# A change to a kernel

A Trainium2 kernel in Tile for eight cores. Each change is traced through the code before it is run; then its result is given, and at the end why.

## The inputs

From the reference program:

~~~python
kernel_name = 'mk_prb_d1_jaxref_r8_8ea115'
_drawn_inputs = setup_float32
def setup_float32(seed: int=0):
    np.random.seed(seed)
    _w = jnp.asarray
    def _L0_attn_setup():
        import jax, jax.numpy as jnp
        import numpy as np
        N_EMBD = 128
        N_HEAD = 16
        HEAD_DIM = N_EMBD // N_HEAD
        LATENT_DIM = N_EMBD // 2
        B, T = (4, 256)
        key = jax.random.key(0)
        ks = jax.random.split(key, 5)
        def init(k, fan_in, fan_out):
            bound = 1.0 / np.sqrt(fan_in)
            return jax.random.uniform(k, (fan_in, fan_out), jnp.float32, -bound, bound)
        return {'x': jax.random.normal(ks[0], (B, T, N_EMBD), jnp.float32), 'Wc_down': init(ks[1], N_EMBD, LATENT_DIM), 'Wq_up': init(ks[2], LATENT_DIM, N_EMBD), 'Wkv_up': init(ks[3], LATENT_DIM, 2 * HEAD_DIM), 'Wc_proj': init(ks[4], N_EMBD, N_EMBD)}
    _L0_attn_in = _L0_attn_setup()
    def _L0_ffn_setup():
        import jax, jax.numpy as jnp
        import numpy as np
        B, S, D, F, E, NS, K = (2, 128, 128, 512, 8, 8, 2)
        FS = F // NS
        key = jax.random.key(0)
        ks = jax.random.split(key, 8)
        scale = 0.02
        return {'hidden_states': jax.random.normal(ks[0], (B, S, D), jnp.float32), 'gate_W': jax.random.normal(ks[1], (E, D), jnp.float32) * scale, 'w1_e': jax.random.normal(ks[2], (E, D, F), jnp.float32) * scale, 'w3_e': jax.random.normal(ks[3], (E, D, F), jnp.float32) * scale, 'w2_e': jax.random.normal(ks[4], (E, F, D), jnp.float32) * scale, 'w1_s': jax.random.normal(ks[5], (NS, D, FS), jnp.float32) * scale, 'w3_s': jax.random.normal(ks[6], (NS, D, FS), jnp.float32) * scale, 'w2_s': jax.random.normal(ks[7], (NS, FS, D), jnp.float32) * scale}
    _L0_ffn_in = _L0_ffn_setup()
    _d = {'L0_attn_x': _L0_attn_in['x'], 'L0_attn_Wc_down': _L0_attn_in['Wc_down'], 'L0_attn_Wq_up': _L0_attn_in['Wq_up'], 'L0_attn_Wkv_up': _L0_attn_in['Wkv_up'], 'L0_attn_Wc_proj': _L0_attn_in['Wc_proj'], 'L0_ffn_gate_W': _L0_ffn_in['gate_W'], 'L0_ffn_w1_e': _L0_ffn_in['w1_e'], 'L0_ffn_w3_e': _L0_ffn_in['w3_e'], 'L0_ffn_w2_e': _L0_ffn_in['w2_e'], 'L0_ffn_w1_s': _L0_ffn_in['w1_s'], 'L0_ffn_w3_s': _L0_ffn_in['w3_s'], 'L0_ffn_w2_s': _L0_ffn_in['w2_s']}
    _x0 = _d['L0_attn_x']
    _d['L0_attn_x'] = jax.random.normal(jax.random.fold_in(jax.random.key(0), 1), (8, 512, 128), dtype=_x0.dtype)
    del _x0
    return _d
def setup_float32(seed=0):
    import zlib
    import numpy as np
    out = dict(_drawn_inputs(seed))
    spreads = {}
    factors = {'L0_attn_Wc_down': 2.803,
     'L0_attn_Wq_up': 8.0,
     'L0_attn_Wkv_up': 2.872,
     'L0_attn_Wc_proj': 2.883,
     'L0_ffn_gate_W': 8.0,
     'L0_ffn_w1_e': 8.0,
     'L0_ffn_w3_e': 8.0,
     'L0_ffn_w2_e': 8.0,
     'L0_ffn_w1_s': 8.0,
     'L0_ffn_w3_s': 8.0,
     'L0_ffn_w2_s': 8.0}
    for name, (base, spread) in spreads.items():
        noise = np.random.default_rng([zlib.crc32(name.encode()), seed]).standard_normal(out[name].shape)
        drawn = base * np.exp(spread * noise) if base else spread * noise
        out[name] = jnp.asarray(drawn.astype(out[name].dtype))
    for name, factor in factors.items():
        out[name] = (out[name] * factor).astype(out[name].dtype)
    return out
def setup_inputs():
    return {k: jnp.asarray(v).astype(jnp.bfloat16) for k, v in setup_float32(0).items()}
~~~

## The kernel

This version passes the check below.

~~~python
import numpy as np
import ml_dtypes
import concourse.bass as bass
import concourse.tile as tile
from concourse import mybir
F32 = mybir.dt.float32
BF = mybir.dt.bfloat16
ALU = mybir.AluOpType
ACTF = mybir.ActivationFunctionType
AX = mybir.AxisListType
CAP = 64
NS = 32
SHIFT = 55.0
SCALE = float(1.0 / np.sqrt(8.0))
def input_shard_spec():
    return {"L0_attn_x": (("core_a", "core_b", "hbm"), None, None)}
def _consts():
    p = np.arange(128)
    c = {}
    c["ident"] = np.eye(128)
    c["kmask"] = (p[:, None] // 8 == np.arange(16)[None, :]).astype(np.float64)
    s = np.arange(NS)
    c["cmask"] = np.where(s[None, :] > p[:, None], -1e30, 0.0)
    c["tri"] = (p[:, None] < p[None, :]).astype(np.float64)
    c["iota"] = np.tile(np.arange(1, CAP + 1), (128, 1))
    c["kone"] = np.tile(((p % 32 == 16) | (p % 32 == 17)).astype(np.float64)[None, :], (128, 1))
    names = list(c)
    offs, o = {}, 0
    for n in names:
        offs[n] = (o, c[n].shape[1])
        o += c[n].shape[1]
    b = np.concatenate([c[n] for n in names], axis=1).astype(ml_dtypes.bfloat16)
    f = np.zeros((128, 2), np.float32)
    f[:, 0] = np.where((p % 32 >= 8) & (p % 32 < 16), -1.0, 0.0)
    f[:, 1] = 1e-5
    return b, f, offs
def kernel(tc, ins, outs):
    nc = tc.nc
    x = ins["L0_attn_x"]
    wd, wq, wkv, wp = (ins["L0_attn_" + n] for n in ("Wc_down", "Wq_up", "Wkv_up", "Wc_proj"))
    gw = ins["L0_ffn_gate_W"]
    w1, w3, w2 = (ins["L0_ffn_" + n] for n in ("w1_e", "w3_e", "w2_e"))
    w1s, w3s, w2s = (ins["L0_ffn_" + n] for n in ("w1_s", "w3_s", "w2_s"))
    out = outs[0]
    cb, cf, offs = _consts()
    cb_d = nc.inline_tensor(cb, name="cb")
    cf_d = nc.inline_tensor(cf, name="cf")
    from contextlib import ExitStack
    es = ExitStack()
    with es:
        cp = es.enter_context(tc.sbuf_pool(name="cp", bufs=1))
        wk = es.enter_context(tc.sbuf_pool(name="wk", bufs=2))
        pp = es.enter_context(tc.sbuf_pool(name="pp", bufs=3))
        ps = es.enter_context(tc.psum_pool(name="ps", bufs=4))
        def m(shape=(128, 512), dt=F32):
            return ps.tile(list(shape), dt, tag="m", name="m")
        def big(shape):
            return ps.tile(list(shape), F32, tag="s2", name="s2", bufs=2)
        x_sb = cp.tile([128, 4, 128], BF, name="x_sb")
        nc.sync.dma_start(out=x_sb[:], in_=x[0].rearrange("(p i) d -> p i d", i=4))
        cbs = cp.tile([128, cb.shape[1]], BF, name="cbs")
        nc.sync.dma_start(out=cbs[:], in_=cb_d[:, :])
        wd_sb = cp.tile([128, 64], BF, name="wd_sb")
        nc.sync.dma_start(out=wd_sb[:], in_=wd[:, :])
        C = {n: cbs[:, o:o + w] for n, (o, w) in offs.items()}
        cfs = cp.tile([128, 2], F32, name="cfs")
        nc.sync.dma_start(out=cfs[:], in_=cf_d[:, :])
        wqkv = cp.tile([64, 144], BF, name="wqkv")
        nc.scalar.dma_start(out=wqkv[:, 0:128], in_=wq[:, :])
        nc.scalar.dma_start(out=wqkv[:, 128:144], in_=wkv[:, :])
        gw_sb = cp.tile([8, 128], BF, name="gw_sb")
        w1s_sb = cp.tile([128, 8, 64], BF, name="w1s_sb")
        w3s_sb = cp.tile([128, 8, 64], BF, name="w3s_sb")
        nc.sync.dma_start(out=w1s_sb[:], in_=w1s.rearrange("n d f -> d n f"))
        nc.sync.dma_start(out=w3s_sb[:], in_=w3s.rearrange("n d f -> d n f"))
        nc.sync.dma_start(out=gw_sb[:], in_=gw[:, :])
        w2s_sb = cp.tile([128, 4, 128], BF, name="w2s_sb")
        nc.sync.dma_start(out=w2s_sb[:], in_=w2s.rearrange("n f d -> (n f) d").rearrange("(p o) d -> p o d", o=4))
        wp_sb = cp.tile([128, 128], BF, name="wp_sb")
        nc.sync.dma_start(out=wp_sb[:], in_=wp[:, :])
        w1_sb = cp.tile([128, 8, 512], BF, name="w1_sb")
        w3_sb = cp.tile([128, 8, 512], BF, name="w3_sb")
        w2_sb = cp.tile([128, 8, 4, 128], BF, name="w2_sb")
        for q in range(4):
            e0, e1 = 2 * q, 2 * q + 2
            nc.sync.dma_start(out=w1_sb[:, e0:e1, :], in_=w1[e0:e1].rearrange("e d f -> d e f"))
            nc.sync.dma_start(out=w3_sb[:, e0:e1, :], in_=w3[e0:e1].rearrange("e d f -> d e f"))
        for q in range(4):
            e0, e1 = 2 * q, 2 * q + 2
            nc.sync.dma_start(out=w2_sb[:, e0:e1, :, :], in_=w2[e0:e1].rearrange("e (p o) d -> p e o d", o=4))
        eps = cp.tile([128, 1], F32, name="eps")
        nc.gpsimd.memset(eps[:], 1e-5)
        scr = cp.tile([128, 2], F32, name="scr")
        nc.vector.memset(scr[:], 1.0)
        nc.scalar.activation(out=scr[:, 0:1], in_=scr[:, 1:2], func=ACTF.Sqrt)
        dummy = cp.tile([128, 512], BF, name="dummy")
        nc.vector.memset(dummy[:], 0.0)
        ones = cp.tile([128, 128], BF, name="ones")
        nc.gpsimd.memset(ones[:], 1.0)
        one = cp.tile([1, 512], BF, name="one")
        nc.vector.memset(one[:], 1.0)
        warm = m()
        for _ in range(9):
            nc.tensor.matmul(warm[:], lhsT=dummy[:, 0:128], rhs=dummy[:], start=True, stop=True)
        negm = cp.tile([128, 4, 16, 32], BF, name="negm")
        nc.gpsimd.memset(negm[:], 0.0)
        nc.gpsimd.memset(negm[:, :, :, 17], -198.0)
        wqst = cp.tile([128, 2, 4, 4, 32], BF, name="wqst")
        nc.vector.memset(wqst[:], 0.0)
        wkst = cp.tile([128, 2, 4, 32], BF, name="wkst")
        nc.vector.memset(wkst[:], 0.0)
        kpad = cp.tile([128, 4, 512], BF, name="kpad")
        nc.gpsimd.memset(kpad[:], 0.0)
        va = cp.tile([128, 4, 9], BF, name="va")
        nc.gpsimd.memset(va[:], 1.0)
        st = cp.tile([128, 4, 6], F32, name="st")
        mv = cp.tile([128, 4, 2], F32, name="mv")
        for i in range(4):
            nc.vector.bn_stats(out=st[:, i, :], in_=x_sb[:, i, :])
        for i in range(4):
            nc.vector.bn_aggr(out=mv[:, i, :], in_=st[:, i, :])
        rstd = cp.tile([128, 4], F32, name="rstd")
        std = cp.tile([128, 4], F32, name="std")
        nc.scalar.activation(out=std[:], in_=mv[:, :, 1], func=ACTF.Sqrt, bias=eps[:], scale=1.0)
        nc.vector.reciprocal(rstd[:], std[:])
        def warmup(n, w=512):
            for _ in range(n):
                nc.tensor.matmul(warm[:, 0:w], lhsT=dummy[:, 0:128], rhs=dummy[:, 0:w], start=True, stop=True)
        def fill(n):
            f = big((128, 2, 512))[:, 0, :]
            for _ in range(n):
                nc.tensor.matmul(f, lhsT=dummy[:, 0:128], rhs=dummy[:], start=True, stop=True)
        wdT_ps = m((64, 128), BF)
        nc.tensor.transpose(wdT_ps[:], wd_sb[:], C["ident"])
        wdT = cp.tile([64, 128], BF, name="wdT")
        nc.scalar.copy(wdT[:], wdT_ps[:])
        warmup(4, 256)
        xnb = cp.tile([128, 4, 128], BF, name="xnb")
        xh = cp.tile([128, 512], BF, name="xh")
        xhp = xh[:].rearrange("c (p i) -> c i p", i=4)
        xts = []
        for ii in range(2):
            xt_ps = m((128, 2, 128), BF)
            xts.append(xt_ps)
            for i in (2 * ii, 2 * ii + 1):
                nc.vector.tensor_scalar(xnb[:, i, :], x_sb[:, i, :], mv[:, i, 0:1], rstd[:, i:i + 1], op0=ALU.subtract, op1=ALU.mult)
                nc.tensor.transpose(xt_ps[:, i % 2, :], xnb[:, i, :], C["ident"])
        warmup(2, 256)
        wf_ps = m((128, 144))
        nc.tensor.matmul(wf_ps[:], lhsT=wdT[:], rhs=wqkv[:], start=True, stop=True)
        wf = cp.tile([128, 2, 144], BF, name="wf")
        nc.scalar.copy(wf[:, 0, :], wf_ps[:])
        wkrep = cp.tile([128, 16, 8], BF, name="wkrep")
        nc.scalar.copy(wkrep[:], wf[:, 0, None, 128:136].to_broadcast([128, 16, 8]))
        for ii in range(2):
            nc.scalar.copy(xhp[:, 2 * ii:2 * ii + 2, :], xts[ii][:])
        q_ps = m()
        nc.tensor.matmul(q_ps[:], lhsT=wf[:, 0, 0:128], rhs=xh[:], start=True, stop=True)
        kr_ps = m((128, NS))
        nc.tensor.matmul(kr_ps[:], lhsT=wkrep[:].rearrange("l h d -> l (h d)"), rhs=xh[:, 0:NS], start=True, stop=True)
        qt = cp.tile([128, 512], BF, name="qt")
        nc.scalar.copy(qt[:], q_ps[:])
        kbd = cp.tile([128, 16, NS], BF, name="kbd")
        nc.vector.tensor_tensor(kbd[:], C["kmask"][:, :, None].to_broadcast([128, 16, NS]),
                                kr_ps[:, None, :].to_broadcast([128, 16, NS]), op=ALU.mult)
        qa = cp.tile([128, 4, 512], BF, name="qa")
        kk = cp.tile([128, 512], BF, name="kk")
        nc.vector.tensor_tensor(wf[:, 1, :], wf_ps[:], wf[:, 0, :], op=ALU.subtract)
        for z in range(2):
            for r in range(2):
                nc.vector.tensor_copy(wkst[:, z, :, 8 * r:8 * r + 8], wf[:, z, None, 128:136].to_broadcast([128, 4, 8]))
                nc.gpsimd.tensor_copy(wqst[:, z, :, :, 8 * r:8 * r + 8], wf[:, z, 0:128].rearrange("l (g j d) -> l g j d", g=4, j=4))
        warmup(3)
        def sample(g):
            sm = m((128, 4, 4, NS))
            for i in range(4):
                nc.tensor.matmul(sm[:, i, :, :], lhsT=qt[:, i * 128:(i + 1) * 128], rhs=kbd[:, 4 * g:4 * g + 4, :], start=True, stop=(i > 0))
                if i == 0:
                    nc.tensor.matmul(sm[:, 0, :, :], lhsT=C["ident"], rhs=C["cmask"][:, None, :].to_broadcast([128, 4, NS]), start=False, stop=True)
            nc.vector.tensor_reduce(out=negm[:, :, 4 * g:4 * g + 4, 16], in_=sm[:], axis=AX.X, op=ALU.max, negate=True)
        def stack(g):
            qg = m()
            for z in range(2):
                nc.tensor.matmul(qg[:], lhsT=wqst[:, z, g, :, :].rearrange("l j c -> l (j c)"), rhs=xh[:], start=(z == 0), stop=False)
            for i in range(4):
                nc.tensor.matmul(qg[:, i * 128:(i + 1) * 128], lhsT=negm[:, i, 4 * g:4 * g + 4, :].rearrange("p j c -> p (j c)"),
                                 rhs=C["ident"], start=False, stop=(i == 3))
            (nc.scalar.copy if g == 0 else nc.vector.tensor_copy)(qa[:, g, :], qg[:])
        sample(0)
        k_ps = big((128, 2, 512))[:, 0, :]
        for z in range(2):
            nc.tensor.matmul(k_ps, lhsT=wkst[:, z, :, :].rearrange("l j c -> l (j c)"), rhs=xh[:], start=(z == 0), stop=False)
        nc.tensor.matmul(k_ps, lhsT=C["kone"][0:1, :], rhs=one[:], start=False, stop=True)
        kh = cp.tile([128, 512], BF, name="kh")
        nc.scalar.copy(kh[:], k_ps)
        nc.scalar.activation(out=scr[:, 0:1], in_=kh[:, 0:1], func=ACTF.Exp)
        warmup(2)
        stack(0)
        nc.vector.scalar_tensor_tensor(kk[:], kh[:], cfs[:, 0:1], k_ps, op0=ALU.mult, op1=ALU.add)
        for j in range(4):
            r = slice(32 * j, 32 * j + 32)
            nc.vector.tensor_copy(kpad[r, j, :], kk[r, :])
        hs = cp.tile([128, 4, 512], BF, name="hs")
        w1f = w1s_sb[:].rearrange("d n f -> d (n f)").rearrange("d (p o) -> d p o", o=4)
        w3f = w3s_sb[:].rearrange("d n f -> d (n f)").rearrange("d (p o) -> d p o", o=4)
        def shared():
            for o in range(4):
                gp, up_ = m(), m()
                nc.tensor.matmul(gp[:], lhsT=w1f[:, :, o], rhs=xh[:], start=True, stop=True)
                nc.tensor.matmul(up_[:], lhsT=w3f[:, :, o], rhs=xh[:], start=True, stop=True)
                th = wk.tile([128, 512], BF, tag="sg", name="sg", bufs=3)
                nc.scalar.activation(out=th[:], in_=gp[:], func=ACTF.Tanh, scale=0.5)
                t = wk.tile([128, 512], BF, tag="st", name="st")
                nc.vector.scalar_tensor_tensor(t[:], th[:], 1.0, gp[:], op0=ALU.add, op1=ALU.mult)
                nc.vector.scalar_tensor_tensor(hs[:, o, :], t[:], 0.03125, up_[:], op0=ALU.mult, op1=ALU.mult)
                yield
        yt = cp.tile([128, 4, 128], BF, name="yt")
        rla = cp.tile([128, 4, 4, 4], F32, name="rla")
        probs = {}
        def scores(g):
            pa, pb = [], []
            probs[g] = (pa, pb, [])
            def score(dst, j, b, t0):
                n = dst.shape[-1]
                nc.tensor.matmul(dst, lhsT=kpad[:, j, b * 128:(b + 1) * 128], rhs=qa[:, g, t0:t0 + n], start=True, stop=True)
            for jp in range(2):
                for kind in range(2):
                    s2 = big((128, 2, 512))
                    for jj in range(2):
                        j = 2 * jp + jj
                        if kind == 0:
                            score(s2[:, jj, :], j, 0, 0)
                        else:
                            score(s2[:, jj, 0:384], j, 1, 128)
                            score(s2[:, jj, 384:512], j, 3, 384)
                    p = pp.tile([128, 2, 512], BF, tag="pa%d" % kind, name="p", bufs=6)
                    nc.scalar.activation(out=p[:], in_=s2[:], func=ACTF.Exp, scale=SCALE)
                    for a in ((0,) if kind == 0 else (0, 384)):
                        nc.gpsimd.affine_select(out=p[:, :, a:a + 128], in_=p[:, :, a:a + 128], compare_op=ALU.is_ge, fill=0.0, base=0,
                                                pattern=[[0, 2], [1, 128]], channel_multiplier=-1)
                    (pa if kind == 0 else pb).append(p)
                    yield
            s2 = big((128, 4, 256))
            for j in range(4):
                score(s2[:, j, :], j, 2, 256)
            pc = pp.tile([128, 4, 256], BF, tag="pc", name="pc", bufs=3)
            nc.scalar.activation(out=pc[:], in_=s2[:], func=ACTF.Exp, scale=SCALE)
            nc.gpsimd.affine_select(out=pc[:, :, 0:128], in_=pc[:, :, 0:128], compare_op=ALU.is_ge, fill=0.0, base=0,
                                    pattern=[[0, 4], [1, 128]], channel_multiplier=-1)
            probs[g][2].append(pc)
            yield
        def attend(g):
            pa, pb, pcs = probs.pop(g)
            y = m((128, 4, 4, 9))
            for j in range(4):
                A, B = pa[j // 2][:, j % 2, :], pb[j // 2][:, j % 2, :]
                for i in range(4):
                    for b in range(i + 1):
                        if b == 0:
                            w = A[:, i * 128:(i + 1) * 128]
                        elif b == 1:
                            w = B[:, (i - 1) * 128:i * 128]
                        elif b == 2:
                            w = pcs[0][:, j, (i - 2) * 128:(i - 1) * 128]
                        else:
                            w = B[:, 384:512]
                        nc.tensor.matmul(y[:, i, j, :], lhsT=w, rhs=va[:, b, :], start=(b == 0), stop=(b == i))
                yield
            rl = rla[:, g, :, :]
            nc.vector.reciprocal(rl, y[:, :, :, 8])
            flg = fl[:, 16 * g:16 * g + 16].rearrange("p (i j) -> p i j", i=4)
            nc.vector.tensor_scalar(flg, rl, 1e34, None, op0=ALU.is_gt)
            nc.vector.scalar_tensor_tensor(flg, rl, 1e-36, flg, op0=ALU.is_lt, op1=ALU.add)
            yield
            nc.vector.tensor_tensor(yt[:, :, 32 * g:32 * g + 32].rearrange("p i (j d) -> p i j d", j=4), y[:, :, :, 0:8],
                                    rla[:, g, :, :, None].to_broadcast([128, 4, 4, 8]), op=ALU.mult)
        h = cp.tile([128, 8, 2, 4, 128], BF, name="h")
        obs = cp.tile([128, 4, 4, 128], BF, name="obs")
        w1v = w1_sb[:].rearrange("d e (p o) -> d e p o", o=4)
        w3v = w3_sb[:].rearrange("d e (p o) -> d e p o", o=4)
        fl = cp.tile([128, 96], BF, name="fl")
        fli = cp.tile([1, 1], mybir.dt.int32, name="fli")
        def unit(e, hf, silu, tag="m"):
            rhs = xg[:, e, 2 * hf:2 * hf + 2, :].rearrange("p i c -> p (i c)")
            if tag == "s":
                gu = big((128, 2, 4, 128))
                gu = (gu[:, 0, :, :], gu[:, 1, :, :])
            else:
                gu = (m((128, 4, 128))[:], m((128, 4, 128))[:])
            for k, w in enumerate((w1v, w3v)):
                for o in range(4):
                    nc.tensor.matmul(gu[k][:, o, :], lhsT=w[:, e, :, o], rhs=rhs, start=True, stop=True)
            sg = wk.tile([128, 4, 128], BF, tag="sg", name="sg", bufs=3)
            hd = h[:, e, hf, :, :]
            nc.scalar.activation(out=sg[:], in_=gu[0], func=ACTF.Silu if silu else ACTF.Tanh, scale=1.0 if silu else 0.5)
            yield
            if silu:
                nc.vector.scalar_tensor_tensor(hd, sg[:], 2.0, gu[1], op0=ALU.mult, op1=ALU.mult)
            else:
                t = wk.tile([128, 4, 128], BF, tag="st", name="st")
                nc.vector.scalar_tensor_tensor(t[:], sg[:], 1.0, gu[0], op0=ALU.add, op1=ALU.mult)
                yield
                nc.vector.tensor_tensor(hd, t[:], gu[1], op=ALU.mult)
        def split(n):
            e = n - 4
            w = (w1f, w3f) if n < 4 else (w1v, w3v)
            def mm(k):
                b = m()
                if n < 4:
                    nc.tensor.matmul(b[:], lhsT=w[k][:, :, n], rhs=xh[:], start=True, stop=True)
                else:
                    for o in range(4):
                        nc.tensor.matmul(b[:, o * 128:(o + 1) * 128], lhsT=w[k][:, e, :, o], rhs=xg[:, e, 0:2, :].rearrange("p i c -> p (i c)"), start=True, stop=True)
                return b
            g = mm(0)
            th = wk.tile([128, 512], BF, tag="sg", name="sg", bufs=3)
            nc.scalar.activation(out=th[:], in_=g[:], func=ACTF.Tanh, scale=0.5)
            yield
            u = mm(1)
            t = wk.tile([128, 512], BF, tag="st", name="st")
            nc.vector.scalar_tensor_tensor(t[:], th[:], 1.0, g[:], op0=ALU.add, op1=ALU.mult)
            yield
            if n < 4:
                nc.vector.scalar_tensor_tensor(hs[:, n, :], t[:], 0.03125, u[:], op0=ALU.mult, op1=ALU.mult)
            else:
                nc.vector.tensor_tensor(h[:, e, 0, :, :], t[:].rearrange("p (o c) -> p o c", o=4), u[:].rearrange("p (o c) -> p o c", o=4), op=ALU.mult)
        def down(hf, q0, q1):
            o_ps = m((128, 2, 2, 128))
            for q in range(q0, q1):
                for i in range(2):
                    for o in range(4):
                        for z in range(2):
                            e = 2 * q + z
                            nc.tensor.matmul(o_ps[64 * z:64 * z + 64, q - q0, i, :], lhsT=h[:, e, hf, o, 64 * i:64 * i + 64], rhs=w2_sb[:, e, o, :], start=(o == 0), stop=(o == 3))
            i0 = 2 * hf
            nc.vector.tensor_tensor(obs[:, q0:q1, i0:i0 + 2, :], o_ps[:, 0:q1 - q0, :, :], gsl[:, q0:q1, i0:i0 + 2, None].to_broadcast([128, q1 - q0, 2, 128]), op=ALU.mult)
        def mix(*its):
            its = list(its)
            while its:
                its = [it for it in its if next(it, "end") != "end"]
        from itertools import chain
        gates = cp.tile([128, 4, 8], BF, name="gates")
        disp = cp.tile([128, 4, 8, CAP], BF, name="disp")
        xg = cp.tile([128, 8, 4, CAP], BF, name="xg")
        cmb = cp.tile([128, 4, 4, 128], BF, name="cmb")
        pos = cp.tile([128, 4, 8], BF, name="pos")
        def route():
            xrT_ps = m((128, 512), BF)
            for i in range(4):
                nc.tensor.transpose(xrT_ps[:, i * 128:(i + 1) * 128], x_sb[:, i, :], C["ident"])
            xrT = cp.tile([128, 512], BF, name="xrT")
            nc.vector.tensor_copy(xrT[:], xrT_ps[:])
            gt_ps = m((128, 8), BF)
            nc.tensor.transpose(gt_ps[:], gw_sb[:], C["ident"][0:8, 0:8])
            gwt = cp.tile([128, 8], BF, name="gwt")
            nc.vector.tensor_copy(gwt[:], gt_ps[:])
            lg_ps = m((128, 5, 8))
            for i in range(4):
                nc.tensor.matmul(lg_ps[:, i, :], lhsT=xrT[:, i * 128:(i + 1) * 128], rhs=gwt[:], start=True, stop=True)
            nc.tensor.matmul(lg_ps[:, 4, :], lhsT=ones[:], rhs=gwt[:], start=True, stop=True)
            gs = cp.tile([128, 4, 8], F32, name="gs")
            nc.vector.tensor_tensor(gs[:], mv[:, :, 0:1].to_broadcast([128, 4, 8]), lg_ps[:, None, 4, :].to_broadcast([128, 4, 8]), op=ALU.mult)
            lg = cp.tile([128, 4, 8], F32, name="lg")
            nc.vector.tensor_tensor(lg[:], lg_ps[:, 0:4, :], gs[:], op=ALU.subtract)
            nc.vector.tensor_tensor(lg[:], lg[:], rstd[:, :, None].to_broadcast([128, 4, 8]), op=ALU.mult)
            top = cp.tile([128, 4, 8], F32, name="top")
            for i in range(4):
                nc.vector.max(out=top[:, i, :], in_=lg[:, i, :])
            sel = cp.tile([128, 4, 8], BF, name="sel")
            nc.vector.tensor_tensor(sel[:], lg[:], top[:, :, 1:2].to_broadcast([128, 4, 8]), op=ALU.is_ge)
            pos_ps = m((128, 4, 8))
            nc.tensor.matmul(pos_ps[:].rearrange("p i e -> p (i e)"), lhsT=C["tri"], rhs=sel[:].rearrange("p i e -> p (i e)"), start=True, stop=True)
            nc.vector.scalar_tensor_tensor(pos[:], pos_ps[:], 1.0, sel[:], op0=ALU.add, op1=ALU.mult)
            ex = cp.tile([128, 4, 8], F32, name="ex")
            nc.vector.tensor_tensor(ex[:], lg[:], top[:, :, 0:1].to_broadcast([128, 4, 8]), op=ALU.subtract)
            nc.scalar.activation(out=ex[:], in_=ex[:], func=ACTF.Exp)
            sume = cp.tile([128, 4], F32, name="sume")
            nc.vector.tensor_reduce(out=sume[:], in_=ex[:], axis=AX.X, op=ALU.add)
            nc.vector.reciprocal(sume[:], sume[:])
            nc.vector.scalar_tensor_tensor(ex[:], ex[:], 0.25, sel[:], op0=ALU.mult, op1=ALU.mult)
            nc.vector.tensor_tensor(gates[:], ex[:], sume[:, :, None].to_broadcast([128, 4, 8]), op=ALU.mult)
        def values():
            v_ps = m((128, 4, 8))
            for i in range(4):
                for z in range(2):
                    nc.tensor.matmul(v_ps[:, i, :], lhsT=xh[:, i * 128:(i + 1) * 128], rhs=wf[:, z, 136:144], start=(z == 0), stop=(z == 1))
            nc.vector.tensor_copy(va[:, :, 0:8], v_ps[:])
        def gather(i):
            nc.vector.tensor_tensor(disp[:, i, :, :], C["iota"][:, None, :].to_broadcast([128, 8, CAP]),
                                    pos[:, i, :, None].to_broadcast([128, 8, CAP]), op=ALU.is_equal)
            xg_ps = m()
            nc.tensor.matmul(xg_ps[:], lhsT=xnb[:, i, :], rhs=disp[:, i, :, :].rearrange("p e c -> p (e c)"), start=True, stop=True)
            nc.vector.tensor_copy(xg[:, :, i, :], xg_ps[:].rearrange("p (e c) -> p e c", e=8))
        gsl = cp.tile([128, 4, 4], F32, name="gsl")
        def slots():
            gs_ps = m((128, 4, 4, 2))
            for i in range(4):
                ct = m((128, 4, 128), BF)
                for q in range(4):
                    d = disp[:, i, 2 * q:2 * q + 2, :].rearrange("p e c -> p (e c)")
                    nc.tensor.transpose(ct[:, q, :], d, C["ident"])
                    nc.tensor.matmul(gs_ps[:, q, i, :], lhsT=d, rhs=gates[:, i, 2 * q:2 * q + 2], start=True, stop=True)
                nc.vector.tensor_copy(cmb[:, i, :, :], ct[:])
                yield
            for z in range(2):
                nc.vector.tensor_copy(gsl[64 * z:64 * z + 64, :, :], gs_ps[64 * z:64 * z + 64, :, :, z])
        s0, s1 = scores(0), scores(1)
        next(s0)
        next(s0)
        route()
        next(s0)
        next(s0)
        sample(1)
        stack(1)
        next(s0)
        next(s1)
        sample(2)
        stack(2)
        next(s1)
        values()
        next(s1)
        sample(3)
        stack(3)
        next(s1)
        gather(0)
        next(s1)
        gather(1)
        nc.vector.tensor_scalar(fl[:, 64:96], pos[:].rearrange("p i e -> p (i e)"), CAP + 0.5, None, op0=ALU.is_gt)
        def end(it):
            for _ in it:
                pass
        misc = {0: lambda: end(attend(0)), 1: lambda: gather(2), 2: lambda: gather(3), 3: lambda: end(attend(1)),
                6: lambda: end(attend(2))}
        sl = slots()
        sc = chain(scores(2), scores(3))
        prev = iter(())
        for k in range(10):
            next(sc)
            end(prev)
            if k in misc:
                misc[k]()
            if k in (4, 5):
                next(sl)
                next(sl)
            if k == 6:
                end(sl)
            if k < 6:
                prev = split(k)
                next(prev)
        es.enter_context(tc.manual_schedule(engines={mybir.EngineType.PE, mybir.EngineType.Activation, mybir.EngineType.DVE}))
        prev = split(6)
        next(prev)
        at = attend(3)
        for _ in range(4):
            next(at)
        next(at)
        next(prev)
        last = split(7)
        next(last)
        fill(1)
        f_ps = big((1, 2, 512))[:, 0, 0:96]
        nc.tensor.matmul(f_ps, lhsT=ones[:, 0:1], rhs=fl[:], start=True, stop=True)
        nc.vector.tensor_reduce(out=fli[:], in_=f_ps, axis=AX.X, op=ALU.max)
        fill(2)
        end(prev)
        end(at)
        end(last)
        bad = nc.values_load(fli[0:1, 0:1], min_val=0, max_val=256)
        with tc.If(bad > 0, preferred_fallthrough_block=False):
            cm = cp.tile([128, 896], BF, name="cm")
            nc.gpsimd.memset(cm[:], 0.0)
            nc.gpsimd.affine_select(out=cm[:], in_=cm[:], compare_op=ALU.is_ge, fill=-1e30, base=384, pattern=[[-1, 896]], channel_multiplier=1)
            kt_ps = m((8, 512))
            for z in range(2):
                nc.tensor.matmul(kt_ps[:], lhsT=wf[:, z, 128:136], rhs=xh[:], start=(z == 0), stop=(z == 1))
            kt = cp.tile([8, 2, 512], BF, name="kt")
            nc.vector.tensor_copy(kt[:, 0, :], kt_ps[:])
            nc.vector.tensor_tensor(kt[:, 1, :], kt_ps[:], kt[:, 0, :], op=ALU.subtract)
            with tc.For_i(0, 16, 1) as hh:
                with tc.For_i(0, 4, 1) as ii:
                    qh_ps = m((8, 128))
                    for z in range(2):
                        nc.tensor.matmul(qh_ps[:], lhsT=wf[:, z, bass.ds(hh * 8, 8)], rhs=xh[:, bass.ds(ii * 128, 128)], start=(z == 0), stop=(z == 1))
                    qh = wk.tile([8, 2, 128], BF, tag="qh", name="qh")
                    nc.vector.tensor_copy(qh[:, 0, :], qh_ps[:])
                    nc.vector.tensor_tensor(qh[:, 1, :], qh_ps[:], qh[:, 0, :], op=ALU.subtract)
                    sc = m()
                    for n, (zq, zk) in enumerate(((0, 0), (0, 1), (1, 0))):
                        nc.tensor.matmul(sc[:], lhsT=qh[:, zq, :], rhs=kt[:, zk, :], start=(n == 0), stop=False)
                    nc.tensor.matmul(sc[:], lhsT=C["ident"], rhs=cm[:, bass.ds(384 - ii * 128, 512)], start=False, stop=True)
                    mx = wk.tile([128, 2], F32, tag="mx", name="mx")
                    nc.vector.tensor_reduce(out=mx[:, 0:1], in_=sc[:], axis=AX.X, op=ALU.max)
                    nc.vector.tensor_scalar(mx[:, 1:2], mx[:, 0:1], -SCALE, None, op0=ALU.mult)
                    pr_ = wk.tile([128, 512], BF, tag="pr", name="pr")
                    nc.scalar.activation(out=pr_[:], in_=sc[:], func=ACTF.Exp, scale=SCALE, bias=mx[:, 1:2])
                    pt_ps = m((128, 512), BF)
                    for b in range(4):
                        nc.tensor.transpose(pt_ps[:, b * 128:(b + 1) * 128], pr_[:, b * 128:(b + 1) * 128], C["ident"])
                    pt = wk.tile([128, 512], BF, tag="pt", name="pt")
                    nc.vector.tensor_copy(pt[:], pt_ps[:])
                    ys = m((128, 9))
                    for b in range(4):
                        nc.tensor.matmul(ys[:], lhsT=pt[:, b * 128:(b + 1) * 128], rhs=va[:, b, :], start=(b == 0), stop=(b == 3))
                    nc.vector.reciprocal(mx[:, 0:1], ys[:, 8:9])
                    nc.vector.tensor_tensor(yt[:, bass.ds(ii, 1), bass.ds(hh * 8, 8)].rearrange("p x d -> p (x d)"), ys[:, 0:8], mx[:, 0:1].to_broadcast([128, 8]), op=ALU.mult)
            rt = cp.tile([128, 4, 128], F32, name="rt")
            nc.vector.memset(rt[:], 0.0)
            with tc.For_i(0, 8, 1) as ee:
                hx = wk.tile([128, 4, 512], BF, tag="hx", name="hx", bufs=1)
                with tc.For_i(0, 4, 1) as oo:
                    gx, ux = m(), m()
                    nc.tensor.matmul(gx[:], lhsT=w1v[:, bass.ds(ee, 1), :, bass.ds(oo, 1)].rearrange("d x p y -> d (x p y)"), rhs=xh[:], start=True, stop=True)
                    nc.tensor.matmul(ux[:], lhsT=w3v[:, bass.ds(ee, 1), :, bass.ds(oo, 1)].rearrange("d x p y -> d (x p y)"), rhs=xh[:], start=True, stop=True)
                    sx = wk.tile([128, 512], BF, tag="sg", name="sg", bufs=3)
                    nc.scalar.activation(out=sx[:], in_=gx[:], func=ACTF.Silu)
                    nc.vector.scalar_tensor_tensor(hx[:, bass.ds(oo, 1), :].rearrange("f x t -> f (x t)"), sx[:], 2.0, ux[:], op0=ALU.mult, op1=ALU.mult)
                hxv = hx[:].rearrange("f o (p i) -> f o p i", i=4)
                with tc.For_i(0, 4, 1) as ii:
                    ox = m((128, 1, 128))
                    for o in range(4):
                        nc.tensor.matmul(ox[:, 0, :], lhsT=hxv[:, o, :, bass.ds(ii, 1)].rearrange("f p x -> f (p x)"), rhs=w2_sb[:, bass.ds(ee, 1), o, :].rearrange("f x d -> f (x d)"), start=(o == 0), stop=(o == 3))
                    tx = wk.tile([128, 1, 128], F32, tag="tx", name="tx", bufs=1)
                    nc.vector.tensor_tensor(tx[:], ox[:], gates[:, bass.ds(ii, 1), bass.ds(ee, 1)].to_broadcast([128, 1, 128]), op=ALU.mult)
                    nc.vector.tensor_tensor(rt[:, bass.ds(ii, 1), :], rt[:, bass.ds(ii, 1), :], tx[:], op=ALU.add)
            nc.vector.tensor_tensor(x_sb[:], x_sb[:], rt[:], op=ALU.add)
            nc.vector.memset(cmb[:], 0.0)
        yT = cp.tile([128, 512], BF, name="yT")
        def turn():
            yT_ps = m((128, 512), BF)
            for i in range(4):
                nc.tensor.transpose(yT_ps[:, i * 128:(i + 1) * 128], yt[:, i, :], C["ident"])
            nc.vector.tensor_copy(yT[:], yT_ps[:])
        yTv = yT[:].rearrange("c (p i) -> c p i", i=4)
        hsv = hs[:].rearrange("f o (p i) -> f o p i", i=4)
        mine = [cp.tile([128, 2, 128], BF, name="mine%d" % z) for z in range(2)]
        every = [cp.tile([128, 8, 256], BF, name="every%d" % z) for z in range(2)]
        outv = out.rearrange("r (p i) d -> p r i d", i=4)
        fins = {}
        def base(z):
            fin = fins[z] = m((128, 2, 128))
            for i in (2 * z, 2 * z + 1):
                f = fin[:, i % 2, :]
                nc.tensor.matmul(f, lhsT=C["ident"], rhs=x_sb[:, i, :], start=(i % 2 == 0), stop=False)
                for o in range(4):
                    nc.tensor.matmul(f, lhsT=hsv[:, o, :, i], rhs=w2s_sb[:, o, :], start=False, stop=False)
                nc.tensor.matmul(f, lhsT=yTv[:, :, i], rhs=wp_sb[:], start=False, stop=False)
        def combine(z, qs):
            for q in qs:
                for i in (2 * z, 2 * z + 1):
                    nc.tensor.matmul(fins[z][:, i % 2, :], lhsT=cmb[:, i, q, :], rhs=obs[:, q, i, :], start=False, stop=(i % 2 == 1 and q == 3))
        def send(z):
            nc.scalar.copy(mine[z][:], fins[z][:])
            for p0, k in (((0, 0),) if z == 0 else ((0, 1), (64, 2))):
                pr_ = slice(p0, 128 if z == 0 else p0 + 64)
                cc.remote_dma_broadcast_einops(every[z][pr_], mine[z][pr_].rearrange("p i d -> p (i d)"), remote_sem=cc.sems[k], repeat="R p f -> S p R f")
        with tc.collective(replica_groups=[list(range(8))], shared_outs=[e[:] for e in every], sems=3) as cc:
            end(unit(4, 0, True, "s"))
            end(unit(5, 0, True, "s"))
            turn()
            end(unit(6, 0, True, "m"))
            down(0, 0, 2)
            end(unit(7, 0, True, "s"))
            end(unit(0, 1, True, "s"))
            end(unit(1, 1, True, "m"))
            down(0, 2, 4)
            end(unit(2, 1, True, "s"))
            base(0)
            end(unit(3, 1, True, "s"))
            combine(0, range(4))
            send(0)
            end(unit(4, 1, True, "s"))
            end(unit(5, 1, True, "m"))
            down(1, 0, 2)
            end(unit(6, 1, True, "s"))
            end(unit(7, 1, True, "s"))
            down(1, 2, 3)
            base(1)
            combine(1, (0, 1, 2))
            down(1, 3, 4)
            combine(1, (3,))
            send(1)
            cc.wait_inc(cc.sems[0], 16, acquire=[every[0][:]])
            cc.wait_inc(cc.sems[1], 16, acquire=[every[1][0:64]])
            cc.wait_inc(cc.sems[2], 16, acquire=[every[1][64:128]])
        nc.sync.dma_start(out=outv[:, :, 0:2, :], in_=every[0][:].rearrange("p r (i d) -> p r i d", i=2))
        nc.sync.dma_start(out=outv[0:64, :, 2:4, :], in_=every[1][0:64].rearrange("p r (i d) -> p r i d", i=2))
        nc.scalar.dma_start(out=outv[64:128, :, 2:4, :], in_=every[1][64:128].rearrange("p r (i d) -> p r i d", i=2))
~~~

## The check

Each version is built for the chip and then run in the instruction-level simulator with its race detector on. The run must end, and the outputs must be finite and agree with the reference within bounds. A version can fail by a data race, a semaphore race, a deadlock, NaN or inf, wrong values, a read of memory that it has not written, or a refusal by the build. The simulator fills memory that was never written with NaN and refuses most reads of bytes that still belong to an earlier tile. Tile gives a tile its slot at its first write; tiles of one tag take their slots in the order in which the code first writes them, while other ready work may be reordered; a deadlock over slots is found when the kernel is built. The race detector takes semaphore waits and drains, with what follows from them, as order. Queue order serves between TensorE's matmuls and transposes, except in the row-tile case below; on another engine it does not order a compute instruction's write after an earlier compute instruction's read, whatever the distance. It also counts as data races, when nothing orders them, two engines on one PSUM bank and 32-partition quadrant, reads included; two matmuls from different row tiles of one tiling mode into one bank and quadrant; and two Pool instructions in which different Q7 cores both read or both write the same 16 partitions, the cores being counted from each operand's start partition. A wait on an engine's compute instruction covers its earlier compute instructions. Most reads of SBUF or PSUM bytes last written under another tensor's name are refused, padding included.

## Change 1, to the kernel above

~~~diff
--- before.py
+++ after.py
@@ -429,6 +429,14 @@
         def end(it):
             for _ in it:
                 pass
+        fins = {}
+        hsv = hs[:].rearrange("f o (p i) -> f o p i", i=4)
+        def start(z):
+            fins[z] = m((128, 2, 128))
+            for i in (2 * z, 2 * z + 1):
+                for o in range(4):
+                    nc.tensor.matmul(fins[z][:, i % 2, :], lhsT=hsv[:, o, :, i], rhs=w2s_sb[:, o, :], start=(i % 2 == 0 and o == 0), stop=False)
+                yield
         misc = {0: lambda: end(attend(0)), 1: lambda: gather(2), 2: lambda: gather(3), 3: lambda: end(attend(1)),
                 6: lambda: end(attend(2))}
         sl = slots()
@@ -457,11 +465,12 @@
         next(prev)
         last = split(7)
         next(last)
-        fill(1)
+        s0 = start(0)
+        next(s0)
         f_ps = big((1, 2, 512))[:, 0, 0:96]
         nc.tensor.matmul(f_ps, lhsT=ones[:, 0:1], rhs=fl[:], start=True, stop=True)
         nc.vector.tensor_reduce(out=fli[:], in_=f_ps, axis=AX.X, op=ALU.max)
-        fill(2)
+        end(s0)
         end(prev)
         end(at)
         end(last)
@@ -531,18 +540,13 @@
                 nc.tensor.transpose(yT_ps[:, i * 128:(i + 1) * 128], yt[:, i, :], C["ident"])
             nc.vector.tensor_copy(yT[:], yT_ps[:])
         yTv = yT[:].rearrange("c (p i) -> c p i", i=4)
-        hsv = hs[:].rearrange("f o (p i) -> f o p i", i=4)
         mine = [cp.tile([128, 2, 128], BF, name="mine%d" % z) for z in range(2)]
         every = [cp.tile([128, 8, 256], BF, name="every%d" % z) for z in range(2)]
         outv = out.rearrange("r (p i) d -> p r i d", i=4)
-        fins = {}
         def base(z):
-            fin = fins[z] = m((128, 2, 128))
             for i in (2 * z, 2 * z + 1):
-                f = fin[:, i % 2, :]
-                nc.tensor.matmul(f, lhsT=C["ident"], rhs=x_sb[:, i, :], start=(i % 2 == 0), stop=False)
-                for o in range(4):
-                    nc.tensor.matmul(f, lhsT=hsv[:, o, :, i], rhs=w2s_sb[:, o, :], start=False, stop=False)
+                f = fins[z][:, i % 2, :]
+                nc.tensor.matmul(f, lhsT=C["ident"], rhs=x_sb[:, i, :], start=False, stop=False)
                 nc.tensor.matmul(f, lhsT=yTv[:, :, i], rhs=wp_sb[:], start=False, stop=False)
         def combine(z, qs):
             for q in qs:
@@ -557,27 +561,29 @@
             end(unit(4, 0, True, "s"))
             end(unit(5, 0, True, "s"))
             turn()
+            base(0)
             end(unit(6, 0, True, "m"))
             down(0, 0, 2)
             end(unit(7, 0, True, "s"))
             end(unit(0, 1, True, "s"))
+            combine(0, (0, 1))
             end(unit(1, 1, True, "m"))
             down(0, 2, 4)
             end(unit(2, 1, True, "s"))
-            base(0)
             end(unit(3, 1, True, "s"))
-            combine(0, range(4))
+            combine(0, (2, 3))
             send(0)
-            end(unit(4, 1, True, "s"))
-            end(unit(5, 1, True, "m"))
+            end(unit(4, 1, True, "m"))
+            end(unit(5, 1, True, "s"))
             down(1, 0, 2)
             end(unit(6, 1, True, "s"))
-            end(unit(7, 1, True, "s"))
+            end(start(1))
+            base(1)
+            end(unit(7, 1, True, "m"))
+            combine(1, (0, 1))
             down(1, 2, 3)
-            base(1)
-            combine(1, (0, 1, 2))
             down(1, 3, 4)
-            combine(1, (3,))
+            combine(1, (2, 3))
             send(1)
             cc.wait_inc(cc.sems[0], 16, acquire=[every[0][:]])
             cc.wait_inc(cc.sems[1], 16, acquire=[every[1][0:64]])
~~~

### Trace

1. The hunks in order:
   - Hunk 1 defines `fins`, `hsv` and the generator `start(z)`. It takes one `m` tile (128,2,128) and issues 4 matmuls per `i`, with a yield after each `i`.
   - Hunk 2 rebinds `s0` to `start(0)`, replaces `fill(1)` by `next(s0)` and replaces `fill(2)` by `end(s0)`.
   - Hunk 3 removes the later `hsv` and `fins`. It also strips the tile allocation and the `hs` matmuls from `base`, whose identity matmul now has `start=False`.
   - Hunk 4 reorders the tail. `base(0)` follows `turn()`, and the combines are split into (0,1) and (2,3). Units (4,1) and (7,1) go to tag `m`, (5,1) goes to `s2`, and `start(1)` comes before `base(1)`.

2. Names. `s0` was `scores(0)`, which yields four times in the double loop and once after `pc`, five in all. The code calls `next(s0)` 2+2+1 = 5 times, and `probs[g][2].append(pc)` precedes the last yield. Nothing is lost by the rebinding. `hs` and `w2s_sb` are created well before `start`, and `base` and `combine` close over the single remaining `fins`. Every name exists before its use.

3. Is `hs` fully written before `start(0)` reads `hsv[:, o, :, i]` for o = 0..3? `split(n)` with n < 4 writes `hs[:, n, :]` after its second yield. In the ten-trip loop, trip k runs `end(prev)` for `split(k-1)`, so trip 4 finishes `split(3)`. `start(0)` comes after the loop, and Tile adds the DVE-to-PE wait from the recorded write. Next, does the `If` body change `hs`? It writes `yt`, `rt`, `hx`, `x_sb` and `cmb`, never `hs`. Reading `hs` ahead of the branch therefore gives the same product.

4. The branch's `x_sb` update and `yt` are read only in `base`, through `rhs=x_sb[:, i, :]` and through `yT`, which is copied in `turn()`. Both remain after the `If`, so the fallback values would still be used.

5. Accumulation flags for z = 0:
   - i=0, o=0 has `start=True`. The Trainium skill's PSUM page says the first matmul clears the written bits of the whole 2 KiB bank over the quadrants it writes. M is 128, so that is all four quadrants.
   - i=0, o=1..3 adds into columns 0..127.
   - i=1, o=0 has `start=False` on columns 128..255, whose bits are clear, so it overwrites; o=1..3 then add.
   - `base(0)` adds identity and projection with `start=False`, and the combines add q = 0..3. The last, i=1 and q=3, has `stop=True`.

   For z = 1, i=2 gives `i % 2 == 0` and starts the bank; i=3 continues. Each of the 2x(4+1+1+4) = 20 matmuls appears exactly once, as before. Could another `start=True` clear these bits midway? Only a tile in the same bank could, and a live tile owns its bank, since the tiles are padded to one. No other `start=True` falls into the bank of `fins[0]` or `fins[1]` while its group is open.

6. PSUM budget: `m` is 4 slots of one bank and `s2` is 2 slots of two banks, 8 banks in all. No tag grows. The question is whether the long-lived `fins[0]` starves `m`. In the manually scheduled part the first writes are:
   - `split(6)` g6 takes slot A.
   - `attend(3)` y takes B.
   - The second `next(prev)` gives u6 in C and emits `t`, the last reader of g6.
   - `split(7)` g7 takes D.
   - `fins[0]` is the fifth and needs A. Its release depends on the ACT Tanh and on the DVE `t` of `split(6)`, both emitted already. `t` depends on nothing issued after it on PE.
   - `end(prev)` releases C and `end(at)` releases B. Then `end(last)` writes u7 into one of those.

   DVE order is: reciprocal and flags, t6, the `fli` reduction, h6, the yt product, t7, h7. The reduction needs `f_ps` on PE, which sits behind the first four `start` matmuls, and those need only t6. No cycle forms.

7. The `If` body with `fins[0]` held leaves three `m` slots. One trip of the inner loop takes `qh_ps`, `sc`, `pt_ps`, `ys`. The fourth can reuse the slot of `qh_ps`, released by its two DVE reads before `sc` is even complete. The expert loop holds `gx` and `ux`, two slots, and later `ox`, one. Would a strict ring return to the held slot? Tile allocates from a free pool, so a held slot is skipped. The first, middle and last trips are alike, since every body tile is dead at the back edge.

8. The tail, slot by slot:
   - `fins[0]` plus yT_ps, released by the DVE copy that `base(0)` also waits for.
   - `unit(6,0,"m")` takes two, making three live; `down(0,0,2)` takes one, making four at most.
   - `unit(1,1,"m")` takes two, freed by the Silu and the h write of unit 6; `down(0,2,4)` takes one more, freed by the `obs` write.
   - `send(0)` copies `fins[0]` and frees it.
   - `unit(4,1,"m")` takes two and `down(1,0,2)` one.
   - `start(1)` takes one and `unit(7,1,"m")` two. `down(1,2,3)` and `down(1,3,4)` take one each; the second can use a slot freed by `unit(7,1)`.

   Every slot waited for is freed by an instruction emitted earlier in the same manual order, so the waits resolve.

9. Data for the moved combines:
   - `combine(0,(0,1))` reads `obs` q 0,1 and i 0,1, written by `down(0,0,2)`.
   - `combine(0,(2,3))` follows `down(0,2,4)`, whose h for experts 4..7 comes from the four `unit(...,0)` calls.
   - `combine(1,(0,1))` follows `down(1,0,2)`, which needs `h[0..3]` half 1, all four units emitted.
   - `combine(1,(2,3))` follows both remaining downs. `down(1,2,3)` needs experts 4,5 and `down(1,3,4)` needs 6,7; all are emitted before.

   No read precedes its writer.

10. Bank conflicts: during the open `fins[0]` group PE alone touches that bank; ACT reads it only in `send(0)`, after the last combine, under a Tile dependency. The same holds for `fins[1]`. The 64-row column writes of `down` stay in their own `o_ps`. The `start` and `base` matmuls use full 128-row contraction and output, so no new row tiles arise.

11. The removed `fill` calls wrote scratch `s2` tiles that nothing read. `f_ps` still takes its own `s2` slot, with the wait on the last reader of that slot. `fl` columns 0..95 are written by the four `attend` calls and the `pos` test before it. Semaphores and the three `remote_dma_broadcast_einops` calls are unchanged.

12. Legality: `start` uses the same bf16 operands and fp32 output as the removed loop in `base`. SBUF gains nothing.

13. Weighing: no fault was reached. The riskiest new access is the open group in `fins[0]` across the branch and the collective. It is closed by its exclusive bank and by `start=(i % 2 == 0 and o == 0)` being its only clear. A residual doubt is a builder limit on a PSUM tile living across the `If`, which no printed line shows. The forecast is a pass.

Verdict before the run: it passes the check (chance of passing: 88 in 100).

### Result

The version deadlocked.

~~~text
concourse.bass_interp.DeadlockException: Deadlock detected!
Tile m_899 (needed by I-893, BassTileConditionalBlock from kernel.py::478) is waiting for a slot of tag 'm' (without tag= or offset=, a tile's tag is its name) of pool 'ps' (bufs=4); only 1 of that tag's slots is held (by m_857), but this control-flow block can't start until as many are free as its body uses.
If the tiles on a line above must be live at the same time, raise bufs= for their tag or give some of them another tag.
Core 0, ins I-1024, InstMatmult from kernel.py::292 deadlocked waiting for instruction I-893, BassTileConditionalBlock from kernel.py::478 to start in instruction I-1024
Core 0, ins I-1025, InstMatmult from kernel.py::292 deadlocked waiting for instruction I-1024, InstMatmult from kernel.py::292 to start in instruction I-1025
Core 0, ins I-1026, InstMatmult from kernel.py::292 deadlocked waiting for instruction I-1025, InstMatmult from kernel.py::292 to start in instruction I-1026
Core 0, ins I-1028, InstMatmult from kernel.py::292 deadlocked waiting for instruction I-1025, InstMatmult from /opt
~~~

## Trying a fix

The message says that `m_899`, needed by the conditional block, waits for a slot of tag `m`, and that only `m_857` holds one of the four. The block starts only when as many `m` slots are free as its body uses, so with three free the body must count four. `m_857` is likely the tile of `start(0)`: `next(s0)` writes it before the `If`, and `send(0)` reads it last, after the `If`. `send(0)` stands behind the unit matmuls, which wait for the block, so the slot never frees. Hunk 2 set this off through `fins[z] = m((128, 2, 128))`. The repair can keep the early group off tag `m` at the branch. Tag `s2` suits: the body takes no `big` tile, and PSUM has no bank left for a larger `bufs`.

~~~diff
--- before.py
+++ after.py
@@ -433,5 +433,5 @@
         hsv = hs[:].rearrange("f o (p i) -> f o p i", i=4)
         def start(z):
-            fins[z] = m((128, 2, 128))
+            fins[z] = big((128, 2, 128))
             for i in (2 * z, 2 * z + 1):
                 for o in range(4):
~~~

All four `m` slots are free at the branch. The two halves still fill 1 KiB of one bank, so the single start flag holds. The new risk is tag `s2`: `fins[0]` keeps one of two slots until `send(0)`, while `f_ps` and the `s` units share the other. Each unit is ended before the next one, so its reads free that slot. `fins[1]` comes after `send(0)`, and no `s` unit follows it. A builder limit across the branch remains a small doubt. Chance of passing: 90 in 100.

The patched version passed the check.

The run confirms that taking `fins[z]` off tag `m` ends the deadlock, and that `s2` carries it through the branch and the tail; the patched version was not run on a chip. The patch cures the fault for the check. Until `send(0)`, `f_ps` and the `s` units have one `s2` slot between them. Giving the branch body fewer `m` tiles is another place to mend.

## Why change 1 failed

The deciding rule is in the message: a control-flow block "can't start until as many are free as its body uses". Reuse inside the body does not help before it is admitted. Before the change, `base` first wrote its tile after the branch, and `end(prev)`, `end(at)` and `end(last)` had emitted the last readers of the earlier `m` tiles, so every slot of the tag could become free.

On a chip. The build stops while the instructions are being ordered, so no program exists and nothing reaches a chip.

The trace in hindsight. Step 7 failed. It counted the remaining slots and the tiles of one inner trip correctly, then wrote "The fourth can reuse the slot of `qh_ps`" and "a held slot is skipped". Both assume that the block has already started and takes its slots one by one.

The printed code showed the parts: `bufs=4`, four `m()` calls in one inner trip, `next(s0)` before the `If`, and `send(0)` after it. Together they ask for five.

Step 8 looked for slots freed by earlier instructions in the tail only; the branch had been left to step 7. Step 13 named the right place, "a builder limit on a PSUM tile living across the `If`", yet left it as a residual doubt. Steps 4, 5 and 9 hold by the printed code. The patched version leaves the moved `base` and `combine` calls and the start flag as the change made them, and it passes; that pass does not show whether the fallback branch was taken.

To carry over. When a change makes a pool tile live across a Tile `If` whose body does not use that tile, add the held tile to the slots of that tag that the branch body uses and compare the sum with `bufs`, because the block waits for its body's slots before it starts.
